# A change to a kernel

A Trainium2 kernel in Tile. Each change is traced through the code before it is run; then its result is given, and at the end why.

## The inputs

From the reference program:

~~~python
kernel_name = 'mk_decoder_postln_d4_seqx_r8_2b7f1e'
~~~

The reference program's inputs, by name, type and shape:

~~~text
x: float32 [8, 56, 256]
ctx_512: float32 [8, 1500, 64]
L0_attn_Wq: float32 [256, 2048]
L0_attn_Wk: float32 [256, 1024]
L0_attn_Wv: float32 [256, 1024]
L0_attn_Wg: float32 [256, 8]
L0_attn_Wc: float32 [2048, 256]
L0_attn_bc: float32 [256]
L0_xattn_Wq: float32 [2048, 256]
L0_xattn_w_kc_q: float32 [16, 128, 192]
L0_xattn_w_kc_kv: float32 [16, 128, 64]
L0_xattn_W_qr: float32 [16, 192, 64]
L0_xattn_W_kr: float32 [16, 64, 64]
L0_xattn_Wo: float32 [256, 2048]
L0_ffn_w_router: float32 [256, 128]
L0_ffn_w_gate: float32 [256, 1024]
L0_ffn_w_up: float32 [256, 1024]
L0_ffn_w_down: float32 [128, 256]
L0_ffn_amplitudes: float32 [128, 8, 2]
L0_ffn_expert_scale: float32 [128]
L0_ffn_shared_w_gate: float32 [256, 256]
L0_ffn_shared_w_up: float32 [256, 256]
L0_ffn_shared_w_down: float32 [256, 256]
L1_attn_q_weight: float32 [256, 256]
L1_attn_k_weight: float32 [256, 256]
L1_attn_v_weight: float32 [256, 256]
L1_attn_o_weight: float32 [256, 256]
L1_attn_q_bias: float32 [256]
L1_attn_k_bias: float32 [256]
L1_attn_v_bias: float32 [256]
L1_attn_o_bias: float32 [256]
L1_xattn_Wq: float32 [256, 256]
L1_xattn_Wkv_expand: float32 [512, 64]
L1_xattn_Wout: float32 [256, 256]
L1_ffn_router_w: float32 [16, 256]
L1_ffn_router_bias: float32 [16]
L1_ffn_Wu: float32 [16, 256, 128]
L1_ffn_Wg: float32 [16, 256, 128]
L1_ffn_Wd: float32 [16, 128, 256]
L1_ffn_Su: float32 [1, 256, 256]
L1_ffn_Sg: float32 [1, 256, 256]
L1_ffn_Sd: float32 [1, 256, 256]
L2_attn_q_w: float32 [256, 256]
L2_attn_kv_w: float32 [128, 256]
L2_attn_c_w: float32 [256, 256]
L2_xattn_Wq: float32 [2048, 256]
L2_xattn_w_kc_q: float32 [16, 128, 192]
L2_xattn_w_kc_kv: float32 [16, 128, 64]
L2_xattn_W_qr: float32 [16, 192, 64]
L2_xattn_W_kr: float32 [16, 64, 64]
L2_xattn_Wo: float32 [256, 2048]
L2_ffn_gate_w: float32 [8, 256]
L2_ffn_w_gate: float32 [8, 128, 256]
L2_ffn_w_up: float32 [8, 128, 256]
L2_ffn_w_down: float32 [8, 256, 128]
L2_ffn_sh_gate: float32 [256, 256]
L2_ffn_sh_up: float32 [256, 256]
L2_ffn_sh_down: float32 [256, 256]
L2_ffn_se_gate_w: float32 [1, 256]
L3_attn_norm_w: float32 [256]
L3_attn_wq: float32 [2048, 256]
L3_attn_wk: float32 [2048, 256]
L3_attn_wv: float32 [2048, 256]
L3_attn_wo: float32 [256, 2048]
L3_attn_qA: float32 [16, 256]
L3_attn_qB: float32 [2048, 16]
L3_attn_kA: float32 [16, 256]
L3_attn_kB: float32 [2048, 16]
L3_attn_vA: float32 [16, 256]
L3_attn_vB: float32 [2048, 16]
L3_attn_oA: float32 [16, 2048]
L3_attn_oB: float32 [256, 16]
L3_xattn_Wq: float32 [2048, 256]
L3_xattn_w_kc_q: float32 [16, 128, 192]
L3_xattn_w_kc_kv: float32 [16, 128, 64]
L3_xattn_W_qr: float32 [16, 192, 64]
L3_xattn_W_kr: float32 [16, 64, 64]
L3_xattn_Wo: float32 [256, 2048]
L3_ffn_router_w: float32 [8, 256]
L3_ffn_wg: float32 [8, 256, 176]
L3_ffn_wu: float32 [8, 256, 176]
L3_ffn_wd: float32 [8, 176, 256]
L3_ffn_sg: float32 [256, 352]
L3_ffn_su: float32 [256, 352]
L3_ffn_sd: float32 [352, 256]
~~~

## The kernel

This version passes the check below. Parts that the changes do not touch are left out, as marked.

~~~python
from contextlib import ExitStack, contextmanager
import numpy as np
import concourse.bass as bass
import concourse.tile as tile
from concourse import bass_isa, mybir
from concourse._compat import with_exitstack
F32 = mybir.dt.float32
U32 = mybir.dt.uint32
AF = mybir.ActivationFunctionType
ALU = mybir.AluOpType
AX = mybir.AxisListType
PSUM = bass.MemoryType.PSUM
NB, S, D = 8, 56, 256
T = NB * S
TT = 112
NT = T // TT
L, DC = 1500, 64
LC, NLC = 125, 12
HL = L // 2
NQ = 16 * S
NP = NQ // 2
WCOLS = 1024
NEG = -1.0e30
LN_EPS = 1e-5
ROUND = 12582912.0
CONST_COLS = {}
def _consts():
    f = np.float32
    parts = {}
    parts["ident"] = np.eye(128, dtype=f)
    t = np.arange(TT)
    same = (t[:, None] // S) == (t[None, :] // S)
    upto = t[None, :] <= t[:, None]
    parts["m_causal"] = np.where(same & upto, 0.0, NEG).astype(f)
    parts["m_causal_t"] = np.ascontiguousarray(parts["m_causal"].T)
    parts["m_block"] = np.where(same, 0.0, NEG).astype(f)
    parts["cumsum"] = (same & (t[:, None] <= t[None, :])).astype(f)
    p = np.arange(128)
    parts["hm8"] = (p[:, None] // 8 == np.arange(16)[None, :]).astype(f)
    parts["hm16"] = (p[:, None] // 16 == np.arange(8)[None, :]).astype(f)
    parts["iota"] = np.broadcast_to(np.arange(128, dtype=f), (128, 128))
    parts["ones"] = np.ones((128, 128), f)
    def tables(n, dim):
        inv = (f(1.0) / f(10000.0) ** (np.arange(0, dim, 2, dtype=f) / f(dim))).astype(f)
        ang = (np.arange(n, dtype=f)[:, None] * inv[None, :]).astype(f)
        return np.sin(ang).astype(f), np.cos(ang).astype(f)
    sin, cos = (np.repeat(a, 2, axis=-1) for a in tables(S, 192))
    parts["xq_cos"] = np.concatenate([cos[:, :96].T, cos[:, 96:].T], axis=1)
    parts["xq_sin"] = np.concatenate([sin[:, 96:].T, -sin[:, :96].T], axis=1)
    sin, cos = tables(S, 16)
    pair = (p % 16) // 2
    parts["r2_cos"] = cos[:, pair].T
    parts["r2_sin"] = sin[:, pair].T * np.where(p % 2 == 0, -1.0, 1.0).astype(f)[:, None]
    half = 64
    theta = (f(1.0) / f(10000.0) ** (np.arange(half, dtype=f) / f(half))).astype(f)
    ang = (np.arange(S, dtype=f)[:, None] * theta[None, :]).astype(f)
    ang = np.concatenate([ang, ang], axis=-1)
    parts["r3_cos"] = np.cos(ang).astype(f).T
    parts["r3_sin"] = np.sin(ang).astype(f).T * np.where(p < half, -1.0, 1.0).astype(f)[:, None]
    cols, at = [], 0
    for name, a in parts.items():
        rows = np.zeros((128, a.shape[1]), f)
# ... lines 63 to 66 left out
    sin, cos = (np.repeat(a, 2, axis=-1) for a in tables(L, DC))
    sin = sin * np.where(np.arange(DC) < DC // 2, -1.0, 1.0).astype(f)
    def chunked(a):
        return a.reshape(2, NLC // 2, LC, DC).transpose(2, 1, 0, 3).reshape(LC, NLC * DC)
    rope = np.concatenate([chunked(cos), chunked(sin)], axis=1)
    return np.concatenate(cols, axis=1).astype(f), rope.astype(f)
CONSTS, KV_ROPE = _consts()
def _rows(a):
    n = a.shape[0] // 128
    return a.reshape(n, 128, -1).transpose(1, 0, 2).reshape(128, -1)
def _beside(*arrays):
    out = []
    for a in arrays:
        a = np.asarray(a)
        a = a.reshape(a.shape[0], -1)
        if a.shape[0] < 128:
            a = np.concatenate([a, np.zeros((128 - a.shape[0], a.shape[1]), a.dtype)])
        out.append(a)
    return np.ascontiguousarray(np.concatenate(out, axis=1))
def _groups(a, n):
    k, m = a.shape[0] // 128, a.shape[1]
    return a.reshape(k, 128, m // n, n).transpose(1, 2, 0, 3).reshape(128, -1)
def _pack(i):
# ... lines 90 to 138 left out
    q, kv = i[p + "q_w"], i[p + "kv_w"]
    k = np.repeat(kv[:64].reshape(4, 1, 16, D), 4, axis=1).reshape(D, D)
    def swapped(a):
        return a.reshape(D // 2, 2, D)[:, ::-1].reshape(D, D)
    w["l2a_1"] = _beside(*[_rows(a.T) for a in (q, swapped(q), k, swapped(k))])
    w["l2a_2"] = _beside(_rows(kv[64:].T), _rows(i[p + "c_w"].T))
    p = "L2_ffn_"
    for n, k in (("g", "w_gate"), ("u", "w_up")):
        w[f"l2f_{n}"] = _groups(i[p + k].reshape(1024, D).T, 512)
    w["l2f_d"] = i[p + "w_down"].transpose(2, 0, 1).reshape(128, -1)
    w["l2f_1"] = _beside(_rows(i[p + "sh_gate"].T), _rows(i[p + "sh_up"].T))
    w["l2f_2"] = _beside(
        _rows(i[p + "sh_down"].T), _rows(i[p + "gate_w"].T), _rows(np.broadcast_to(i[p + "se_gate_w"].T, (D, 128)))
    )
    p = "L3_attn_"
    for n in "qkv":
        w[f"l3a_{n}"] = _groups(i[p + "w" + n].T, 512)
    w["l3a_o"] = _rows(i[p + "wo"].T)
    def spread(blocks, axis):
        out = []
        for n, a in enumerate(blocks):
            out.append(a)
            if n < 2:
                out.append(np.zeros_like(a))
        return np.concatenate(out, axis=axis)
    w["l3a_b"] = spread([i[p + k].T for k in ("qB", "kB", "vB")], 0)
    w["l3a_a"] = _beside(
        _rows(spread([i[p + k].T for k in ("qA", "kA", "vA")], 1)), _rows(i[p + "norm_w"][:, None]),
        _rows(i[p + "oA"].T), i[p + "oB"].T,
    )
# ... lines 169 to 171 left out
    w["l3f_d"] = i[p + "wd"].reshape(8, 2, 88, D).transpose(2, 0, 1, 3).reshape(88, -1)
    w["l3f_1"] = _rows(i[p + "sg"])
    w["l3f_2"] = _rows(i[p + "su"])
    w["l3f_3"] = i[p + "sd"].reshape(4, 88, D).transpose(1, 0, 2).reshape(88, -1)
    w["l3f_t"] = _rows(i[p + "router_w"].T)
    w["consts"] = CONSTS
    w["kv_rope"] = KV_ROPE
    return {k: np.ascontiguousarray(v) for k, v in w.items()}
STEP = {"l0x_c": 768, "l2x_c": 768, "l0x_r": 768, "l2x_r": 768, "l3x_r": 768, "l3f_g": 704, "l3f_u": 704}
class Decoder:
    def __init__(self, ctx, tc, ins, out):
        self.tc, self.nc, self.ins, self.out = tc, tc.nc, ins, out
        pool = lambda name, bufs, **k: ctx.enter_context(tc.tile_pool(name=name, bufs=bufs, **k))
# ... lines 185 to 188 left out
        self.C = self.cpool.tile([128, CONSTS.shape[1]], F32, name="consts")
        nc.scalar.dma_start(self.C, ins["consts"])
        self.X = self.cpool.tile([TT, NT, D], F32, name="X")
        nc.sync.dma_start(self.X, ins["x"])
        self.xT = self.cpool.tile([128, 2, T], F32, name="xT")
        self.kv = self.cpool.tile([LC, NB, NLC // 2, 2, DC], F32, name="kv_tok")
        self.loaded = {}
        self.ident = self.const("ident")
        self.ones = self.const("ones")
    def const(self, name):
        at, rows, cols = CONST_COLS[name]
        return self.C[:rows, at : at + cols]
    @contextmanager
    def psum(self, twos, ones):
        with ExitStack() as ctx:
            pool = lambda name, bufs: ctx.enter_context(self.tc.tile_pool(name=name, bufs=bufs, space=PSUM))
            self.ps2, self.ps1 = pool("ps2", twos), pool("ps1", ones)
            rest = 8 - 2 * twos - ones
            self.psa = pool("psa", rest) if rest else None
            yield
    def bank2(self, name):
        return self.ps2.tile([128, 2, 512], F32, tag="ps2", name=name)
    def bank(self, name):
        return self.ps1.tile([128, 512], F32, tag="ps1", name=name)
    def load(self, *names):
        for name in names:
# ... lines 215 to 221 left out
            for at in range(0, cols, step):
                n = min(step, cols - at)
                t = self.wpool.tile([128, width], F32, tag=tag, bufs=bufs, name=name)
# ... lines 225 to 227 left out
    def parts(self, name):
        return self.loaded.pop(name)
    def fields(self, name, *cols):
        (t,), at, out = self.parts(name), 0, []
        for c in cols:
            out.append(t[:, at : at + c])
            at += c
        assert at == t.shape[1], (name, at, t.shape)
        return out
    def heads(self, name, n=128):
        parts = [t.rearrange("p (c m) -> p c m", c=2) for t in self.parts(name)]
        per = parts[0].shape[2] // n
        return lambda c, j: parts[j // per][:, c, j % per * n : (j % per + 1) * n]
    def heads_of(self, part):
        return [part[:, k * 512 : (k + 1) * 512].rearrange("p (c n) -> p c n", c=2) for k in range(2)]
    def rowsets(self, name, n):
        parts = self.parts(name)
        per = parts[0].shape[1] // n
        return lambda j: parts[j // per][:, j % per * n : (j % per + 1) * n]
    def mm(self, out, terms):
        for n, (lhsT, rhs) in enumerate(terms):
            self.nc.tensor.matmul(out, lhsT, rhs, start=n == 0, stop=n == len(terms) - 1)
    def tok(self, t):
        return slice(t * TT, (t + 1) * TT)
    def transpose_x(self, src, dst, scale=None):
        nc = self.nc
        for c in range(2):
            ps = self.bank("ps_xT")
            for t in range(NT):
                nc.tensor.transpose(ps[:, self.tok(t)], src[:, t, c * 128 : (c + 1) * 128], self.ident[:TT, :TT])
            if scale is None:
                nc.scalar.copy(dst[:, c, :], ps[:, :T])
            else:
                nc.scalar.mul(dst[:, c, :], ps[:, :T], scale[:, c : c + 1])
    def rsqrt(self, v, eps, name):
        nc = self.nc
        a, r, e = (self.small.tile([TT, NT], F32, tag=f"rs{n}", name=f"{name}{n}") for n in range(3))
        nc.vector.tensor_scalar_add(a, v, eps)
        nc.scalar.activation(r, a, AF.Sqrt)
        nc.vector.reciprocal(r, r)
        nc.vector.tensor_tensor(e, a, r, ALU.mult)
        nc.vector.tensor_tensor(e, e, r, ALU.mult)
        nc.vector.tensor_scalar(e, e, -0.5, 1.5, ALU.mult, ALU.add)
        nc.vector.tensor_tensor(r, r, e, ALU.mult)
        return r
    def finish(self, terms_of, twice=False, last=False):
        mv = self.moments()
        for t in range(NT):
            self.add(mv, t, terms_of(t), twice)
        self.norm(mv, last)
    def moments(self):
        return self.small.tile([TT, NT, 2], F32, tag="mv", name="mv")
    def add(self, mv, t, terms, twice=False):
        nc, X = self.nc, self.X
        ps = self.bank("ps_y")
        self.mm(ps[:TT, :D], terms)
        if twice:
            nc.vector.scalar_tensor_tensor(X[:, t, :], X[:, t, :], 2.0, ps[:TT, :D], ALU.mult, ALU.add)
        else:
            nc.vector.tensor_tensor(X[:, t, :], X[:, t, :], ps[:TT, :D], ALU.add)
        st = self.small.tile([TT, 6], F32, tag="st", name="st")
        nc.vector.bn_stats(st, X[:, t, :])
        nc.vector.bn_aggr(mv[:, t, :], st)
    def norm(self, mv, last=False):
        nc, X = self.nc, self.X
        r = self.rsqrt(mv[:, :, 1], LN_EPS, "rstd")
        for t in range(NT):
            nc.vector.tensor_scalar(X[:, t, :], X[:, t, :], mv[:, t, 0:1], r[:, t : t + 1], ALU.subtract, ALU.mult)
        if last:
            nc.sync.dma_start(self.out, X)
        else:
            self.transpose_x(X, self.xT)
    def expanded(self, pool, n):
        sel = pool.tile([n, n, 128], F32, name="sel")
        self.nc.vector.tensor_copy(sel, self.ident[:n, :n].unsqueeze(2).to_broadcast([n, n, 128]))
        return sel
    def context(self):
# ... lines 305 to 308 left out
        for k in range(2):
            t = self.wpool.tile([128, WCOLS], F32, tag="w", bufs=16, name="kv_tab")
            nc.scalar.dma_start(t[:LC, :n], self.ins["kv_rope"][:, k * n : (k + 1) * n])
            tab.append(t[:LC, :n].rearrange("p (c d) -> p c d", d=DC))
        for b in range(NB):
            raw = self.wpool.tile([128, WCOLS], F32, tag="w", bufs=16, name="raw")[:LC, :n]
            raw = raw.rearrange("p (c d) -> p c d", d=DC)
            nc.scalar.dma_start(raw, self.ins["ctx"][:, b].rearrange("p c u d -> p (c u) d"))
            rot = self.wpool.tile([128, WCOLS], F32, tag="w", bufs=16, name="rot")[:LC, :n]
# ... lines 318 to 322 left out
    def l0_attn(self):
        nc, tc, ident = self.nc, self.tc, self.ident
        wq, wk, wv = (self.heads(f"l0a_{n}") for n in "qkv")
# ... lines 326 to 329 left out
        with tc.tile_pool(name="l0a", bufs=2) as pool:
            yT = pool.tile([128, 16, T], F32, bufs=1, name="yT")
# ... lines 332 to 336 left out
            z = pool.tile([TT, 32], F32, bufs=1, name="z")
            nc.vector.tensor_scalar_add(z, ps[:TT, :32], 6.906768)
            e = pool.tile([TT, 32], F32, bufs=1, name="e")
# ... lines 340 to 342 left out
            lg = pool.tile([TT, NT, 8], F32, bufs=1, name="lg")
# ... lines 344 to 347 left out
            by_tok = pool.tile([TT, NT, 8], F32, bufs=1, name="by_tok")
# ... lines 349 to 352 left out
            by_head = pool.tile([8, T], F32, bufs=1, name="by_head")
            nc.scalar.copy(by_head, ps[:8, :T])
            maskT = self.const("m_causal_t").unsqueeze(1).to_broadcast([TT, NT, TT])
            for h in range(8):
# ... lines 357 to 359 left out
                q = pool.tile([128, 2, T], F32, name="q")
# ... lines 361 to 363 left out
                k = pool.tile([128, T], F32, name="k")
# ... lines 365 to 371 left out
                v = pool.tile([TT, NT, 128], F32, name="v")
# ... lines 373 to 375 left out
                dec = pool.tile([TT, NT, TT], F32, name="dec")
# ... lines 377 to 385 left out
                a = pool.tile([TT, NT, 2, TT], F32, name="a")
# ... lines 387 to 397 left out
                rec = pool.tile([TT, 8], F32, name="rec")
                nc.vector.tensor_scalar_add(rec, nps[:TT, :8], 1e-6)
                nc.vector.reciprocal(rec, rec)
                y = pool.tile([TT, 8, 128], F32, name="y")
# ... lines 402 to 411 left out
    def xattn(self, n):
        nc, tc = self.nc, self.tc
        qrT, krT = self.rowsets(f"l{n}x_r", 192), self.rowsets(f"l{n}x_k", DC)
        kckv, wo = self.rowsets(f"l{n}x_v", DC), self.rowsets(f"l{n}x_o", D)
        with tc.tile_pool(name="xa", bufs=1) as outer:
            wm = outer.tile([128, 8, D], F32, name="wm")
            qa = outer.tile([128, NB * NQ], F32, name="qa")
            with tc.tile_pool(name="xq", bufs=2) as pool:
                wqk = pool.tile([128, 2, 16, 2, DC], F32, bufs=1, name="wqk")
# ... lines 421 to 439 left out
            with tc.tile_pool(name="xs", bufs=1) as pool:
                self.x_tiles(pool, qa, wm)
    def x_queries(self, n, pool, wqk, qa):
        nc, xT = self.nc, self.xT
        def by_batch(a):
            return a.rearrange("p (b s) -> p b s", b=NB)
        flat = qa.rearrange("p (b o n) -> p b o n", b=NB, o=2)
        def out(h, ps):
            n0, n1 = h // 2 * S, (h // 2 + 1) * S
            for a, b, at in ((0, NP, 0),) if h % 2 == 0 else ((0, 256, 64), (256, 320, -256), (320, NP, 0)):
                a, b = max(a, n0), min(b, n1)
                if a < b:
                    nc.scalar.copy(flat[:, :, h % 2, a + at : b + at], by_batch(ps)[:, :, a - n0 : b - n0])
        if n == 3:
            wq = self.rowsets(f"l{n}x_q", 256)
            kcq = [a.rearrange("p (q h k) -> p q h k", q=2, h=4) for a in self.parts(f"l{n}x_c")]
            m2 = pool.tile([128, 16, DC], F32, bufs=1, name="m2")
# ... lines 457 to 463 left out
            m3 = pool.tile([128, 2, 16, 2, DC], F32, bufs=1, name="m3")
# ... lines 465 to 477 left out
        wq, kcq = self.heads(f"l{n}x_q"), self.rowsets(f"l{n}x_c", 192)
        def table(name):
            return self.const(name).rearrange("p (a s) -> p a s", a=2).unsqueeze(2).to_broadcast([96, 2, NB, S])
        cos, sin = table("xq_cos"), table("xq_sin")
        def rotated(h):
            ps = self.bank("ps_qh")
            self.mm(ps[:, :T], [(wq(c, h), xT[:, c, :]) for c in range(2)])
            qh = pool.tile([128, T], F32, name="qh")
# ... lines 486 to 490 left out
            rope = pool.tile([96, 2, T], F32, bufs=3, name="rope")
            turn = pool.tile([96, 2, T], F32, name="turn")
# ... lines 493 to 506 left out
    def x_tiles(self, pool, qa, wm):
        nc, tc, ident, kv = self.nc, self.tc, self.ident, self.kv
        HC, QL = NLC // 2, HL // 2
        NI, G0, G1 = 7, 256, NP - 256
        mv = self.moments()
        kvTs, sums, groups, accs, es = {}, {}, {}, {}, {}
        def pe(*args, **kw):
            tc.keep_in_program_order(nc.tensor.matmul(*args, **kw))
        def turn(out, of, m):
            tc.keep_in_program_order(nc.tensor.transpose(out, of, ident[:m, :m]))
        def columns(b):
            kvTs[b] = pool.tile([128, 2, QL], F32, bufs=2, name="kvT")
            sums[b] = pool.tile([128, 8], F32, bufs=3, name="sums")
            for u in range(2):
                ps = self.bank("ps_kvT")
                for c in range(3):
                    turn(ps[:, c * LC : (c + 1) * LC], kv[:, b, 3 * u + c].rearrange("p u d -> p (u d)"), LC)
                nc.scalar.copy(kvTs[b][:, u, :], ps[:, :QL])
        def scores(n):
            b, i = divmod(n, NI)
            at = b * NQ + (0, 1, 4, 5, 2, 3, 6)[i] * 128
            sc = pool.tile([128, 2, HL], F32, bufs=3, name="sc")
            tops = pool.tile([128, 4], F32, bufs=3, name="tops")
            for u in range(2):
                ps = self.bank2("ps_sc")
                for half in range(2):
                    rows = slice(half * DC, (half + 1) * DC)
                    pe(ps[:, half, :QL], qa[rows, at : at + 128], kvTs[b][rows, u, :], start=True, stop=True)
                nc.vector.tensor_scalar(
                    sc[:, :, u * QL : (u + 1) * QL], ps[:, :, :QL], 1.0, None, ALU.mult, ALU.max, accum_out=tops[:, u : u + 1]
                )
            nc.vector.tensor_scalar(tops[:, 2:3], tops[:, 0:1], tops[:, 1:2], -1.0, ALU.max, ALU.mult)
            es[n] = sc.rearrange("p u n -> p (u n)"), tops
        def weights(n):
            b, i = divmod(n, NI)
            e, tops = es[n]
            nc.scalar.activation(e, e, AF.Exp, bias=tops[:, 2:3], accum_out=sums[b][:, i : i + 1])
        def turned(n):
            b, i = divmod(n, NI)
            e, _ = es.pop(n)
            g, k = divmod(i, 4)
            if k == 0:
                groups[b, g] = pool.tile([LC, NLC, 2 * (G1 if g else G0)], F32, name=f"pT{g}")
            pT = groups[b, g]
            for a in range(3):
                ps = self.bank("ps_eT")
                for c in range(4):
                    l0 = (4 * a + c) * LC
                    turn(ps[:LC, c * 128 : (c + 1) * 128], e[:, l0 : l0 + LC], 128)
                (nc.vector.tensor_copy if a == 1 else nc.scalar.copy)(
                    pT[:, 4 * a : 4 * a + 4, k * 128 : (k + 1) * 128], ps[:LC].rearrange("p (c q) -> p c q", c=4)
                )
        def gather(b, g, part):
            n = G1 if g else G0
            if (b, 0) not in accs:
                accs[b, 0] = self.psa.tile([128, 512], F32, name="ps_acc")
            acc, pT = accs[b, 0], groups[b, g]
            for k in range(4 * part, 4 * part + 4):
                a, c = divmod(k, HC)
                for odd in range(2):
                    pe(
                        acc[odd * DC : (odd + 1) * DC, g * G0 : g * G0 + n], kv[:, b, c, a, :],
                        pT[:, k, odd * n : (odd + 1) * n], start=k == 0, stop=k == NLC - 1,
                    )
        def divided(b):
            s, acc = sums.pop(b), accs.pop((b, 0))
            nc.vector.reciprocal(s[:, :7], s[:, :7])
            num = pool.tile([128, NP], F32, name="num")
# ... lines 575 to 588 left out
        def output(t):
            cc = qa[:, t * 2 * NQ : (t * 2 + 1) * NQ].rearrange("p (j n) -> p j n", n=TT)
            self.add(mv, t, [(cc[:, j, :], wm[:, j, :]) for j in range(8)])
# ... lines 592 to 615 left out
    def router(self, pool, w, n, k, eps=0.0, bias=None, best_of_scores=False):
        nc, xT, ident = self.nc, self.xT, self.ident
        small = lambda name, *shape: pool.tile([TT, *shape], F32, bufs=1, name=name)
        ps = self.bank("ps_lg")
# ... lines 620 to 623 left out
        mx, r = small("mx", NT), small("r", NT)
        wide = lambda a: a.unsqueeze(2).to_broadcast([TT, NT, n])
# ... lines 626 to 635 left out
        i8 = pool.tile([TT, NT, 8], U32, bufs=1, name="i8")
# ... lines 637 to 653 left out
        ps = self.bank("ps_comb")
        for t in range(NT):
            nc.tensor.transpose(ps[:n, self.tok(t)], e[:, t, :], ident[:TT, :TT])
        comb = pool.tile([n, T], F32, bufs=1, name="comb")
        nc.scalar.copy(comb, ps[:n, :T])
        return comb
    def glu(self, pool, out, gate, up, factor=None):
        nc, m = self.nc, out.shape[0]
        ps = self.bank2("ps_glu")
        for j, w in enumerate((gate, up)):
            self.mm(ps[:m, j, :T], [(w(c), self.xT[:, c, :]) for c in range(2)])
        act = pool.tile([128, T], F32, name="act")[:m]
# ... lines 666 to 673 left out
    def l0_ffn(self):
# ... lines 675 to 678 left out
        amp, scale = self.fields("l0f_t", 16, 1)
        wr, sg, su, sd = (a.rearrange("p (c n) -> p c n", c=2) for a in (wr, sg, su, sd))
        with tc.tile_pool(name="l0f", bufs=2) as pool:
            comb = self.router(pool, wr, 128, 4, eps=1e-8, best_of_scores=True)
            sq = pool.tile([128, 8, 2], F32, bufs=1, name="sq")
            nc.vector.tensor_tensor(sq.rearrange("p k c -> p (k c)"), amp, amp, ALU.mult)
            mix = pool.tile([128, 8], F32, bufs=1, name="mix")
            nc.vector.tensor_reduce(mix, sq, AX.X, ALU.add)
            tot = pool.tile([128, 1], F32, bufs=1, name="mtot")
# ... lines 688 to 691 left out
            wide = pool.tile([128, 8, 128], F32, bufs=1, name="mixw")
            nc.vector.tensor_copy(wide, mix.unsqueeze(2).to_broadcast([128, 8, 128]))
            h = pool.tile([128, 8, T], F32, bufs=1, name="h0")
# ... lines 695 to 698 left out
            hs = pool.tile([128, 2, T], F32, bufs=1, name="hs0")
# ... lines 700 to 705 left out
    def l1_ffn(self):
# ... lines 707 to 712 left out
        with tc.tile_pool(name="l1f", bufs=2) as pool:
            comb = self.router(pool, wr, 16, 2, bias=bias)
            sel = self.expanded(pool, 16)
            h = pool.tile([128, 18, T], F32, bufs=1, name="h1")
# ... lines 717 to 725 left out
    def l2_ffn(self):
# ... lines 727 to 732 left out
        with tc.tile_pool(name="l2f", bufs=2) as pool:
# ... lines 734 to 737 left out
            sig = pool.tile([128, T], F32, bufs=1, name="sig")
            nc.scalar.activation(sig, ps[:, :T], AF.Sigmoid)
            h = pool.tile([128, 10, T], F32, bufs=1, name="h2")
# ... lines 741 to 750 left out
    def l3_ffn(self):
# ... lines 752 to 756 left out
        with tc.tile_pool(name="l3f", bufs=2) as pool:
            comb = self.router(pool, wr, 8, 2, eps=1e-20, best_of_scores=True)
            sel = self.expanded(pool, 8)
            h = pool.tile([88, 20, T], F32, bufs=1, name="h3")
# ... lines 761 to 769 left out
    def softmax8(self, pool, ps, scale, sums):
        nc = self.nc
        view = ps[:TT, :, :T].rearrange("p u (j k) -> p u j k", k=TT)
        mx = pool.tile([TT, 2, 4], F32, name="smx")
        nc.vector.tensor_reduce(mx, view, AX.X, ALU.max)
        e = pool.tile([TT, 8, TT], F32, name="prob")
        e4 = e.rearrange("p (u j) k -> p u j k", u=2)
        nc.vector.tensor_tensor(e4, view, mx.unsqueeze(3).to_broadcast([TT, 2, 4, TT]), ALU.subtract)
        nc.scalar.activation(e, e, AF.Exp, scale=scale)
        nc.vector.tensor_reduce(sums, e, AX.X, ALU.add)
        return e
    def transposed8(self, pool, e):
        nc = self.nc
        ps = self.bank2("ps_pT")
        for j in range(8):
            nc.tensor.transpose(ps[:TT, j // 4, (j % 4) * TT : (j % 4 + 1) * TT], e[:, j, :], self.ident[:TT, :TT])
        eT = pool.tile([TT, 8, TT], F32, name="probT")
        nc.scalar.copy(eT.rearrange("p (u j) k -> p u (j k)", u=2), ps[:TT, :, :T])
        return eT
    def small_heads(self, pool, qT, kT, v, dk, mask, scale, vcol, oT):
        nc, ident = self.nc, self.ident
        hm = self.const(f"hm{dk}")
        o = pool.tile([TT, NT, D], F32, bufs=1, name="o")
        mask = mask.unsqueeze(1).to_broadcast([TT, 4, TT])
        for g in range(D // dk // 8):
            ch, base = g * 8 * dk // 128, (g * 8) % (128 // dk)
            km = pool.tile([128, 8, T], F32, bufs=1, name="km")
# ... lines 797 to 799 left out
            for t in range(NT):
# ... lines 801 to 806 left out
                rec = pool.tile([TT, 8], F32, name="srec")
# ... lines 808 to 819 left out
    def qdq(self, pool, out, x, s, name):
        nc = self.nc
        r = pool.tile(list(s.shape), F32, bufs=1, name="r" + name)
        nc.vector.reciprocal(r, s)
        nc.vector.tensor_tensor(out, x, r.unsqueeze(2).to_broadcast(list(x.shape)), ALU.mult)
        nc.vector.tensor_scalar(out, out, ROUND, ROUND, ALU.add, ALU.subtract)
        nc.vector.tensor_scalar(out, out, 7.0, -8.0, ALU.min, ALU.max)
        nc.vector.tensor_tensor(out, out, s.unsqueeze(2).to_broadcast(list(x.shape)), ALU.mult)
    def decompose(self, pool, src, res, cb):
        nc = self.nc
        G = T // 32
        tile_ = lambda name, n: pool.tile([128, n], F32, bufs=1, name=name)
        x = src.rearrange("p c (g k) -> p (c g) k", k=32)
        y = res.rearrange("p c (g k) -> p (c g) k", k=32)
        lo, mid, cmax = tile_("lo", 2 * G), tile_("mid", 2 * G), tile_("cmax", 2 * G)
# ... lines 835 to 838 left out
        wide = mid.unsqueeze(2).to_broadcast([128, 2 * G, 32])
        nc.gpsimd.tensor_copy(cb.rearrange("p c (g k) -> p (c g) k", k=32), wide)
        nc.vector.tensor_tensor(y, x, wide, ALU.subtract)
        nc.vector.tensor_reduce(cmax, y, AX.X, ALU.max, apply_absolute_value=True)
# ... lines 843 to 855 left out
    def l1_attn(self):
        nc, tc, ident = self.nc, self.tc, self.ident
# ... lines 858 to 861 left out
        with tc.tile_pool(name="l1a", bufs=2) as pool:
            dT = pool.tile([128, 4, 2, D], F32, bufs=1, name="dT")
            with tc.tile_pool(name="l1w", bufs=1) as wp:
                s = wp.tile([128, 8], F32, name="ws")
                dq = wp.tile([128, 8, D], F32, name="dq")
# ... lines 867 to 879 left out
            res = pool.tile([128, 2, T], F32, bufs=1, name="res")
            cb = pool.tile([128, 2, T], F32, bufs=1, name="cb")
            self.decompose(pool, self.xT, res, cb)
            qk = []
            for m, b in ((0, bq), (1, bk)):
# ... lines 885 to 891 left out
                d = pool.tile([128, 2, T], F32, bufs=1, name=f"qk{m}")
# ... lines 893 to 895 left out
            def by_token(m, t, bias, res, cb):
                return (
                    [(res[:, c, self.tok(t)], dT[:, m, c, :]) for c in range(2)]
                    + [(cb[:, c, self.tok(t)], wT(m, c)) for c in range(2)]
                    + [(self.ones[:1, :TT], bias[:1, :])]
                )
            v = pool.tile([TT, NT, D], F32, bufs=1, name="v1")
# ... lines 903 to 906 left out
            oT = pool.tile([128, 2, T], F32, bufs=1, name="oT1")
            self.small_heads(pool, qk[0], qk[1], v, 8, self.const("m_block"), 8.0**-0.5, lambda h: 8 * h, oT)
            res2 = pool.tile([128, 2, T], F32, bufs=1, tag="res", name="res2")
            cb2 = pool.tile([128, 2, T], F32, bufs=1, tag="cb", name="cb2")
            self.decompose(pool, oT, res2, cb2)
            self.finish(lambda t: by_token(3, t, bo, res2, cb2))
    def l1_xattn(self):
        nc, tc, xT = self.nc, self.tc, self.xT
        wq, wo = self.fields("l1x_1", 512, 512)
        wk, wv, cT = self.fields("l1x_2", D, D, T)
        wq, wo = (a.rearrange("p (c n) -> p c n", c=2) for a in (wq, wo))
        with tc.tile_pool(name="l1x", bufs=2) as pool:
            q = pool.tile([128, 2, T], F32, bufs=1, name="q")
            k = pool.tile([128, 2, T], F32, bufs=1, name="k")
# ... lines 921 to 927 left out
            v = pool.tile([TT, NT, D], F32, bufs=1, name="v")
# ... lines 929 to 932 left out
            oT = pool.tile([128, 2, T], F32, bufs=1, name="oT")
            self.small_heads(pool, q, k, v, 16, self.const("m_causal"), 0.25, lambda h: 16 * h, oT)
            self.finish(lambda t: [(oT[:, c, self.tok(t)], wo[:, c, :]) for c in range(2)])
    def l2_attn(self):
# ... lines 937 to 939 left out
        wv, wo = self.fields("l2a_2", 128, 512)
        wv, wo = (a.rearrange("p (c n) -> p c n", c=2) for a in (wv, wo))
        tab = [self.const(n).unsqueeze(1).to_broadcast([128, NB, S]) for n in ("r2_cos", "r2_sin")]
        with tc.tile_pool(name="l2a", bufs=2) as pool:
            qk = []
            for m in range(2):
                d = [pool.tile([128, 2, T], F32, bufs=1, name=f"qk{m}{j}") for j in range(2)]
                for j in range(2):
                    ps = self.bank2("ps_qk2")
                    for o in range(2):
                        at = slice(o * 128, (o + 1) * 128)
                        self.mm(ps[:, o, :T], [(w4[2 * m + j][:, c, at], xT[:, c, :]) for c in range(2)])
                        view = lambda a: a.rearrange("p (b s) -> p b s", b=NB)
                        nc.vector.tensor_tensor(view(d[j][:, o, :]), view(ps[:, o, :T]), tab[j], ALU.mult)
                nc.gpsimd.tensor_tensor(d[0], d[0], d[1], ALU.add)
                qk.append(d[0])
            v = pool.tile([TT, NT, 64], F32, bufs=1, name="v2")
            ps = self.bank("ps_v2")
            for t in range(NT):
                self.mm(ps[:TT, t * 64 : (t + 1) * 64], [(xT[:, c, self.tok(t)], wv[:, c, :]) for c in range(2)])
            nc.scalar.copy(v.rearrange("p t d -> p (t d)"), ps[:TT, : NT * 64])
            oT = pool.tile([128, 2, T], F32, bufs=1, name="oT2")
            self.small_heads(pool, qk[0], qk[1], v, 16, self.const("m_causal"), 0.25, lambda h: h // 4 * 16, oT)
            self.finish(lambda t: [(oT[:, c, self.tok(t)], wo[:, c, :]) for c in range(2)])
    def l3_attn(self):
        nc, tc, ident, X = self.nc, self.tc, self.ident, self.X
        wq, wk, wv = (self.heads(f"l3a_{n}") for n in "qkv")
        wo, lb = self.rowsets("l3a_o", D), self.rowsets("l3a_b", 128)
        la, nw, oa, ob = self.fields("l3a_a", 160, 2, 256, D)
        la = la.rearrange("p (c n) -> p c n", c=2)
        oa = oa.rearrange("p (h n) -> p h n", h=16)
        with tc.tile_pool(name="l3a", bufs=2) as pool:
            yT = pool.tile([128, 16, T], F32, bufs=1, name="yT")
            hT = pool.tile([128, 2, T], F32, bufs=1, name="hT")
            low = pool.tile([80, T], F32, bufs=1, name="low")
            lowo = pool.tile([16, T], F32, bufs=1, name="lowo")
            with tc.tile_pool(name="l3n", bufs=1) as np_:
                hx = np_.tile([TT, NT, D], F32, name="hx")
                ss = np_.tile([TT, NT], F32, name="ss")
# ... lines 979 to 982 left out
                for t in range(NT):
                    nc.vector.tensor_scalar_mul(hx[:, t, :], X[:, t, :], r[:, t : t + 1])
                self.transpose_x(hx, hT, scale=nw)
            ps = self.bank("ps_low")
            self.mm(ps[:80, :T], [(la[:, c, :], hT[:, c, :]) for c in range(2)])
            nc.scalar.mul(low, ps[:80, :T], 1.0 / 16.0)
            cos = self.const("r3_cos").unsqueeze(1).to_broadcast([128, 2 * NB, S])
            sin = self.const("r3_sin").unsqueeze(1).to_broadcast([128, 2 * NB, S])
            cos4 = self.const("r3_cos").unsqueeze(1).unsqueeze(1).to_broadcast([128, 2, NB, S])
            mask = self.const("m_causal").unsqueeze(1).to_broadcast([TT, NT, TT])
            for pair in range(8):
                pps = self.bank2("ps_p")
                vv, qks = [], []
                for i in range(2):
                    h = 2 * pair + i
                    ps = self.bank2("ps_qk3")
                    for j, w in enumerate((wq, wk)):
                        lo = slice(32 * j, 32 * j + 16)
                        self.mm(ps[:, j, :T], [(w(c, h), hT[:, c, :]) for c in range(2)] + [(lb(h)[lo, :], low[lo, :])])
                    sw = pool.tile([128, 2, T], F32, bufs=1, name="sw")
                    nc.scalar.copy(sw[:64], ps[64:, :, :T])
                    nc.scalar.copy(sw[64:], ps[:64, :, :T])
                    qk = pool.tile([128, 2, T], F32, name="qk3")
                    nc.vector.tensor_tensor(
                        qk.rearrange("p j (b s) -> p j b s", b=NB), ps[:, :, :T].rearrange("p j (b s) -> p j b s", b=NB),
                        cos4, ALU.mult,
                    )
                    flat = sw.rearrange("p j (b s) -> p (j b) s", b=NB)
                    nc.gpsimd.tensor_tensor(flat, flat, sin, ALU.mult)
                    nc.gpsimd.tensor_tensor(qk, qk, sw, ALU.add)
                    qks.append(qk)
                    ps = self.bank("ps_v3")
                    for t in range(NT):
                        self.mm(
                            ps[:TT, t * 128 : (t + 1) * 128],
                            [(hT[:, c, self.tok(t)], wv(c, h)) for c in range(2)] + [(low[64:80, self.tok(t)], lb(h)[64:80, :])],
                        )
                    v = pool.tile([TT, NT, 128], F32, bufs=3, name="v3")
                    nc.scalar.copy(v.rearrange("p t d -> p (t d)"), ps[:TT])
                    vv.append(v)
                    nc.tensor.matmul(pps[:TT, i, :T], ident[:TT, :TT], mask, start=True, stop=False)
                    for t in range(NT):
                        nc.tensor.matmul(
                            pps[:TT, i, self.tok(t)], qk[:, 0, self.tok(t)], qk[:, 1, self.tok(t)],
                            start=False, stop=t == NT - 1,
                        )
                rec = pool.tile([TT, 8], F32, name="rec3")
                e = self.softmax8(pool, pps, 128.0**-0.5, rec)
                nc.vector.reciprocal(rec, rec)
                nc.gpsimd.tensor_tensor(e, e, rec.unsqueeze(2).to_broadcast([TT, 8, TT]), ALU.mult)
                eT = self.transposed8(pool, e)
                ps = self.bank2("ps_y3")
                for i in range(2):
                    for t in range(NT):
                        self.mm(ps[:, i, self.tok(t)], [(vv[i][:, t, :], eT[:, i * NT + t, :])])
                nc.scalar.copy(yT[:, 2 * pair : 2 * pair + 2, :], ps[:, :, :T])
            ps = self.bank("ps_lowo")
            self.mm(ps[:16, :T], [(oa[:, h, :], yT[:, h, :]) for h in range(16)])
            nc.scalar.mul(lowo, ps[:16, :T], 1.0 / 16.0)
            self.finish(
                lambda t: [(yT[:, h, self.tok(t)], wo(h)) for h in range(16)] + [(lowo[:, self.tok(t)], ob[:16, :])],
                twice=True,
            )
STEPS = (
# ... lines 1047 to 1055 left out
    ("l3_attn", "l3a_a l3a_b l3a_q l3a_k l3a_v l3a_o"),
# ... lines 1057 to 1060 left out
def decoder_kernel(ctx: ExitStack, tc: tile.TileContext, ins, out, steps=STEPS):
    d = Decoder(ctx, tc, ins, out)
    d.load(*steps[0][1].split())
    for n, (step, _) in enumerate(steps):
        cross = step.startswith("xattn")
        with d.psum(*((2, 3) if cross else (3, 2))):
            if n == 0:
                d.transpose_x(d.X, d.xT)
                d.context()
            if n + 1 < len(steps):
                d.load(*steps[n + 1][1].split())
            if cross:
                d.xattn(int(step[-1]))
            else:
                getattr(d, step)()
    return d
def kernel(**inputs):
    import concourse.bacc as _bacc
    from concourse.bass_utils import run_bass_kernel_spmd as _run
    arrays = _pack({k: np.asarray(v) for k, v in inputs.items()})
    nc = _bacc.Bacc("TRN2", target_bir_lowering=False, num_devices=1)
    ins = {k: nc.dram_tensor(f"in_{k}", a.shape, mybir.dt.from_np(a.dtype), kind="ExternalInput").ap() for k, a in arrays.items()}
    out = nc.dram_tensor("out_dram", (TT, NT, D), F32, kind="ExternalOutput").ap()
    with tile.TileContext(nc) as tc:
        decoder_kernel(tc, ins, out)
    r = _run(nc, [{f"in_{k}": a for k, a in arrays.items()}], core_ids=[0])
    return np.asarray(r.results[0]["out_dram"]).transpose(1, 0, 2).reshape(NB, S, D)
~~~

## The check

Each version is built for the chip and then run in the instruction-level simulator with its race detector on. The run must end, and the outputs must be finite and agree with the reference within bounds. A version can fail by a data race, a semaphore race, a deadlock, NaN or inf, wrong values, a read of memory that it has not written, or a refusal by the build. The simulator fills memory that was never written with NaN and refuses most reads of bytes that still belong to an earlier tile. Tile gives a tile its slot at its first write; tiles of one tag take their slots in the order in which the code first writes them, while other ready work may be reordered; a deadlock over slots is found when the kernel is built.

## Change 1, to the kernel above

~~~diff
--- before.py
+++ after.py
@@ -5,6 +5,7 @@
 from concourse import bass_isa, mybir
 from concourse._compat import with_exitstack
 F32 = mybir.dt.float32
+BF16 = mybir.dt.bfloat16
 U32 = mybir.dt.uint32
 AF = mybir.ActivationFunctionType
 ALU = mybir.AluOpType
@@ -21,6 +22,7 @@
 NP = NQ // 2
 WCOLS = 1024
 NEG = -1.0e30
+MASKED = -(2.0**100)
 LN_EPS = 1e-5
 ROUND = 12582912.0
 CONST_COLS = {}
@@ -36,6 +38,7 @@
     parts["m_block"] = np.where(same, 0.0, NEG).astype(f)
     parts["cumsum"] = (same & (t[:, None] <= t[None, :])).astype(f)
     p = np.arange(128)
+    parts["m_later"] = np.where((np.arange(S)[None, :] > p[:, None] % 64) & (p[:, None] % 64 < S), MASKED, 0.0).astype(f)
     parts["hm8"] = (p[:, None] // 8 == np.arange(16)[None, :]).astype(f)
     parts["hm16"] = (p[:, None] // 16 == np.arange(8)[None, :]).astype(f)
     parts["iota"] = np.broadcast_to(np.arange(128, dtype=f), (128, 128))
@@ -154,18 +157,12 @@
     for n in "qkv":
         w[f"l3a_{n}"] = _groups(i[p + "w" + n].T, 512)
     w["l3a_o"] = _rows(i[p + "wo"].T)
-    def spread(blocks, axis):
-        out = []
-        for n, a in enumerate(blocks):
-            out.append(a)
-            if n < 2:
-                out.append(np.zeros_like(a))
-        return np.concatenate(out, axis=axis)
-    w["l3a_b"] = spread([i[p + k].T for k in ("qB", "kB", "vB")], 0)
-    w["l3a_a"] = _beside(
-        _rows(spread([i[p + k].T for k in ("qA", "kA", "vA")], 1)), _rows(i[p + "norm_w"][:, None]),
-        _rows(i[p + "oA"].T), i[p + "oB"].T,
-    )
+    low = np.zeros((128, 9 * D), np.float32)
+    for n, k in enumerate("qkvo"):
+        a, b = i[p + k + "A"], i[p + k + "B"].T
+        low[32 * n : 32 * n + 16] = np.concatenate((a, b) if k == "o" else (b, a), axis=1)
+    w["l3a_l"] = low[:, : 8 * D]
+    w["l3a_a"] = _beside(low[:, 8 * D :], _rows(i[p + "norm_w"][:, None]))
     p = "L3_ffn_"
     for n, k in (("g", "wg"), ("u", "wu")):
         w[f"l3f_{n}"] = _groups(i[p + k].transpose(1, 0, 2).reshape(D, -1), 352)
@@ -963,16 +960,49 @@
             self.finish(lambda t: [(oT[:, c, self.tok(t)], wo[:, c, :]) for c in range(2)])
     def l3_attn(self):
         nc, tc, ident, X = self.nc, self.tc, self.ident, self.X
-        wq, wk, wv = (self.heads(f"l3a_{n}") for n in "qkv")
-        wo, lb = self.rowsets("l3a_o", D), self.rowsets("l3a_b", 128)
-        la, nw, oa, ob = self.fields("l3a_a", 160, 2, 256, D)
-        la = la.rearrange("p (c n) -> p c n", c=2)
-        oa = oa.rearrange("p (h n) -> p h n", h=16)
+        w = {n: self.parts(f"l3a_{n}") for n in "qkvo"}
+        wide = self.rowsets("l3a_l", 128)
+        narrow, nw = self.fields("l3a_a", D, 2)
+        R = 64 + S
+        def own(u):
+            return slice(0, 64) if u == 0 else slice(64, R)
+        def cols(b):
+            return slice(b * S, b * S + (64 if b % 2 == 0 else S))
+        def pe(*args, **kw):
+            tc.keep_in_program_order(nc.tensor.matmul(*args, **kw))
+        def summed(out, terms):
+            for n, (lhsT, rhs) in enumerate(terms):
+                pe(out, lhsT, rhs, start=n == 0, stop=n == len(terms) - 1)
+        def merged(k):
+            n = "qkvo".index(k)
+            rows = slice(32 * n, 32 * n + 16)
+            for part, t in enumerate(w[k]):
+                for half in range(2):
+                    ps = self.bank("ps_low")
+                    if k == "o":
+                        for j in range(2):
+                            self.mm(ps[:, j * D : (j + 1) * D], [(wide(4 * part + 2 * half + j)[rows], narrow[rows])])
+                    else:
+                        for j in range(4):
+                            at = slice(j * 128, (j + 1) * 128)
+                            self.mm(ps[:, at], [(narrow[rows, half * 128 : (half + 1) * 128], wide(4 * part + j)[rows])])
+                    to = t[:, half * 512 : (half + 1) * 512]
+                    nc.vector.scalar_tensor_tensor(to, ps, 1.0 / 16.0, to, ALU.mult, ALU.add)
+        for k in "qkv":
+            merged(k)
+        def head(k, c, h):
+            return w[k][h // 4][:, c * 512 + h % 4 * 128 : c * 512 + (h % 4 + 1) * 128]
         with tc.tile_pool(name="l3a", bufs=2) as pool:
             yT = pool.tile([128, 16, T], F32, bufs=1, name="yT")
             hT = pool.tile([128, 2, T], F32, bufs=1, name="hT")
-            low = pool.tile([80, T], F32, bufs=1, name="low")
-            lowo = pool.tile([16, T], F32, bufs=1, name="lowo")
+            V = pool.tile([128, NB, 8, 128], F32, bufs=1, name="V")
+            E = [pool.tile([128, NT, 2, 64], F32, bufs=1, name=f"E{n}") for n in range(2)]
+            for e in E:
+                nc.gpsimd.memset(e[:, :, :, S:], 0.0)
+            idb = pool.tile([128, 128], BF16, bufs=1, name="idb")
+            nc.vector.tensor_copy(idb, ident)
+            later = pool.tile([128, S], BF16, bufs=1, name="later")
+            nc.vector.tensor_copy(later, self.const("m_later"))
             with tc.tile_pool(name="l3n", bufs=1) as np_:
                 hx = np_.tile([TT, NT, D], F32, name="hx")
                 ss = np_.tile([TT, NT], F32, name="ss")
@@ -983,66 +1013,90 @@
                 for t in range(NT):
                     nc.vector.tensor_scalar_mul(hx[:, t, :], X[:, t, :], r[:, t : t + 1])
                 self.transpose_x(hx, hT, scale=nw)
-            ps = self.bank("ps_low")
-            self.mm(ps[:80, :T], [(la[:, c, :], hT[:, c, :]) for c in range(2)])
-            nc.scalar.mul(low, ps[:80, :T], 1.0 / 16.0)
-            cos = self.const("r3_cos").unsqueeze(1).to_broadcast([128, 2 * NB, S])
+            cos4 = self.const("r3_cos").unsqueeze(1).unsqueeze(1).to_broadcast([128, 2, NB, S])
             sin = self.const("r3_sin").unsqueeze(1).to_broadcast([128, 2 * NB, S])
-            cos4 = self.const("r3_cos").unsqueeze(1).unsqueeze(1).to_broadcast([128, 2, NB, S])
-            mask = self.const("m_causal").unsqueeze(1).to_broadcast([TT, NT, TT])
-            for pair in range(8):
-                pps = self.bank2("ps_p")
-                vv, qks = [], []
+            qks, soft, ets = {}, {}, {}
+            def products(h):
+                ps = self.bank2("ps_qk3")
+                for j, k in enumerate("qk"):
+                    summed(ps[:, j, :T], [(head(k, c, h), hT[:, c, :]) for c in range(2)])
+                sw = pool.tile([128, 2, T], F32, name="sw")
+                nc.scalar.copy(sw[:64], ps[64:, :, :T])
+                nc.scalar.copy(sw[64:], ps[:64, :, :T])
+                qk = qks[h] = pool.tile([128, 2, T], F32, bufs=4, name="qk3")
+                view = lambda a: a.rearrange("p j (b s) -> p j b s", b=NB)
+                nc.vector.tensor_tensor(view(qk), view(ps[:, :, :T]), cos4, ALU.mult)
+                flat = sw.rearrange("p j (b s) -> p (j b) s", b=NB)
+                nc.vector.tensor_tensor(flat, flat, sin, ALU.mult)
+                nc.gpsimd.tensor_tensor(qk, qk, sw, ALU.add)
+            def values(b):
+                ps = self.bank2("ps_v3")
+                for part in range(4):
+                    wv = w["v"][part].rearrange("p (c x y n) -> p c x y n", c=2, x=2, y=2)
+                    for i in range(2):
+                        rows, at = (own(0), cols(b)) if i == 0 and b % 2 == 0 else (slice(64 * i, 64 * i + S), slice(b * S, b * S + S))
+                        summed(ps[rows, part // 2, part % 2 * D : (part % 2 + 1) * D], [(hT[:, c, at], wv[:, c, :, i, :]) for c in range(2)])
+                to = V[:, b].rearrange("p (z x) n -> p z (x n)", z=2)
+                if b % 2 == 0:
+                    nc.scalar.copy(to[:R], ps[:R])
+                else:
+                    nc.scalar.copy(to[:S], ps[:S])
+                    nc.vector.tensor_copy(to[64:R], ps[64:R])
+            def scores(n):
+                ps = self.bank("ps_s3")
+                pe(ps[:, :T], idb, later.unsqueeze(1).to_broadcast([128, 8, S]), start=True, stop=False)
                 for i in range(2):
-                    h = 2 * pair + i
-                    ps = self.bank2("ps_qk3")
-                    for j, w in enumerate((wq, wk)):
-                        lo = slice(32 * j, 32 * j + 16)
-                        self.mm(ps[:, j, :T], [(w(c, h), hT[:, c, :]) for c in range(2)] + [(lb(h)[lo, :], low[lo, :])])
-                    sw = pool.tile([128, 2, T], F32, bufs=1, name="sw")
-                    nc.scalar.copy(sw[:64], ps[64:, :, :T])
-                    nc.scalar.copy(sw[64:], ps[:64, :, :T])
-                    qk = pool.tile([128, 2, T], F32, name="qk3")
-                    nc.vector.tensor_tensor(
-                        qk.rearrange("p j (b s) -> p j b s", b=NB), ps[:, :, :T].rearrange("p j (b s) -> p j b s", b=NB),
-                        cos4, ALU.mult,
-                    )
-                    flat = sw.rearrange("p j (b s) -> p (j b) s", b=NB)
-                    nc.gpsimd.tensor_tensor(flat, flat, sin, ALU.mult)
-                    nc.gpsimd.tensor_tensor(qk, qk, sw, ALU.add)
-                    qks.append(qk)
-                    ps = self.bank("ps_v3")
+                    qk = qks.pop(2 * n + i)
                     for t in range(NT):
-                        self.mm(
-                            ps[:TT, t * 128 : (t + 1) * 128],
-                            [(hT[:, c, self.tok(t)], wv(c, h)) for c in range(2)] + [(low[64:80, self.tok(t)], lb(h)[64:80, :])],
-                        )
-                    v = pool.tile([TT, NT, 128], F32, bufs=3, name="v3")
-                    nc.scalar.copy(v.rearrange("p t d -> p (t d)"), ps[:TT])
-                    vv.append(v)
-                    nc.tensor.matmul(pps[:TT, i, :T], ident[:TT, :TT], mask, start=True, stop=False)
-                    for t in range(NT):
-                        nc.tensor.matmul(
-                            pps[:TT, i, self.tok(t)], qk[:, 0, self.tok(t)], qk[:, 1, self.tok(t)],
-                            start=False, stop=t == NT - 1,
-                        )
-                rec = pool.tile([TT, 8], F32, name="rec3")
-                e = self.softmax8(pool, pps, 128.0**-0.5, rec)
-                nc.vector.reciprocal(rec, rec)
-                nc.gpsimd.tensor_tensor(e, e, rec.unsqueeze(2).to_broadcast([TT, 8, TT]), ALU.mult)
-                eT = self.transposed8(pool, e)
+                        for u in range(2):
+                            b = 2 * t + u
+                            pe(
+                                ps[own(u), (2 * t + i) * S : (2 * t + i + 1) * S], qk[:, 0, cols(b)], qk[:, 1, b * S : (b + 1) * S],
+                                start=False, stop=i == 1 and t == NT - 1,
+                            )
+                view = ps[:R, :T].rearrange("p (j k) -> p j k", k=S)
+                mx, sums = pool.tile([128, 8], F32, name="mx3"), pool.tile([128, 8], F32, name="sums3")
+                nc.vector.tensor_reduce(mx[:R], view, AX.X, ALU.max)
+                e = E[n % 2].rearrange("p t i k -> p (t i) k")[:R, :, :S]
+                nc.vector.tensor_tensor(e, view, mx[:R].unsqueeze(2).to_broadcast([R, 8, S]), ALU.subtract)
+                nc.scalar.activation(e, e, AF.Exp, scale=128.0**-0.5)
+                nc.vector.tensor_reduce(sums[:R], e, AX.X, ALU.add)
+                nc.vector.reciprocal(sums[:R], sums[:R])
+                nc.vector.tensor_tensor(e, e, sums[:R].unsqueeze(2).to_broadcast([R, 8, S]), ALU.mult)
+            def turned(n):
+                ps = self.bank("ps_eT")
+                for t in range(NT):
+                    of = E[n % 2][:R, t].rearrange("p i k -> p (i k)")
+                    tc.keep_in_program_order(nc.tensor.transpose(ps[:, t * 128 : t * 128 + R], of, ident[:R, :R]))
+                eT = ets[n] = pool.tile([128, NT, 2, S], F32, name="eT3")
+                of = ps.rearrange("p (t u q) -> p (t u) q", u=2, q=64)[:, :, :S]
+                nc.scalar.copy(eT.rearrange("p t u q -> p (t u) q"), of)
+            def outputs(n):
+                eT = ets.pop(n)
                 ps = self.bank2("ps_y3")
-                for i in range(2):
-                    for t in range(NT):
-                        self.mm(ps[:, i, self.tok(t)], [(vv[i][:, t, :], eT[:, i * NT + t, :])])
-                nc.scalar.copy(yT[:, 2 * pair : 2 * pair + 2, :], ps[:, :, :T])
-            ps = self.bank("ps_lowo")
-            self.mm(ps[:16, :T], [(oa[:, h, :], yT[:, h, :]) for h in range(16)])
-            nc.scalar.mul(lowo, ps[:16, :T], 1.0 / 16.0)
-            self.finish(
-                lambda t: [(yT[:, h, self.tok(t)], wo(h)) for h in range(16)] + [(lowo[:, self.tok(t)], ob[:16, :])],
-                twice=True,
-            )
+                for b in range(NB):
+                    for i in range(2):
+                        rows = slice(64 * i, 64 * i + S)
+                        pe(ps[:, i, b * S : (b + 1) * S], V[rows, b, n, :], eT[rows, b // 2, b % 2, :], start=True, stop=True)
+                nc.scalar.copy(yT[:, 2 * n : 2 * n + 2, :], ps[:, :, :T])
+            for n in range(10):
+                if n < 8:
+                    products(2 * n)
+                if n == 5:
+                    merged("o")
+                if n >= 2:
+                    turned(n - 2)
+                if n < 8:
+                    products(2 * n + 1)
+                if n < 2:
+                    for b in range(4 * n, 4 * n + 4):
+                        values(b)
+                if n >= 2:
+                    outputs(n - 2)
+                if 1 <= n <= 8:
+                    scores(n - 1)
+            wo = lambda h: w["o"][h // 4][:, h % 4 * D : (h % 4 + 1) * D]
+            self.finish(lambda t: [(yT[:, h, self.tok(t)], wo(h)) for h in range(16)], twice=True)
 STEPS = (
     ("l0_attn", "l0a_t l0a_q l0a_k l0a_v l0a_c"),
     ("xattn0", "l0x_r l0x_k l0x_v l0x_o l0x_q l0x_c"),
@@ -1053,7 +1107,7 @@
     ("l2_attn", "l2a_1 l2a_2"),
     ("xattn2", "l2x_r l2x_k l2x_v l2x_o l2x_q l2x_c"),
     ("l2_ffn", "l2f_2 l2f_1 l2f_g l2f_u l2f_d"),
-    ("l3_attn", "l3a_a l3a_b l3a_q l3a_k l3a_v l3a_o"),
+    ("l3_attn", "l3a_l l3a_a l3a_q l3a_k l3a_v l3a_o"),
     ("xattn3", "l3x_r l3x_k l3x_v l3x_o l3x_c l3x_q"),
     ("l3_ffn", "l3f_t l3f_1 l3f_2 l3f_g l3f_u l3f_3 l3f_d"),
 )
~~~

### Trace

1. Hunks in order.
- `BF16` and `MASKED = -(2.0**100)` are added.
- `m_later`: a new constant [128, 56] in `consts`.
- `_pack`: `l3a_l` [128, 2048] and `l3a_a` [128, 258] replace `l3a_b` and the old `l3a_a`. Block n of "qkvo" lies at partitions 32n..32n+16.
- `merged(k)`: matmuls into `ps_low` (tag ps1, 2 slots), added in place into the weight tiles `w[k]`.
- New SBUF tiles: `V`, `E0`, `E1`, `idb`, `later`, `mx3`, `sums3`, `eT3` (2 slots); `sw` now has 2 slots and `qk3` 4.
- `products`, `values`, `outputs` use `bank2` (3 slots); `scores`, `turned` use `bank`.
- A 10-trip loop, then `finish` without the `lowo` term.
- `STEPS`: `l3a_l l3a_a` are loaded first.

2. Packing. Does `low[32n:32n+16]` fit 9·D = 2304 columns? For q, k, v, `b` = B.T is [16, 2048] (16 heads of 128, as the old `lb(h)` read it) and `a` is [16, 256]. For o, `a` = oA is [16, 2048] (the old `_rows(oA.T)` gave 256 columns) and `b` is [16, 256]. Both sum to 2304. `fields("l3a_a", D, 2)` asserts 258, and `_beside` gives 256 + 2.

3. `merged`, values. `_groups(..., 512)` with k=2 gives parts of [c, 512], four heads each. For q, half = c and `ps[:, at]` = A[:, half chunk].T @ B.T[:, head 4·part+j], the layout of `t[:, half*512:]`. For o, each 1024-column part holds four heads of 256; head `4*part + 2*half + j` lands at column half·512 + j·256. The factor 1/16 equals the old `nc.scalar.mul(low, ..., 1.0 / 16.0)`. All 512 columns are written, each by a single `start=True` matmul, which clears bits and leaves earlier data readable. The split into parts is in `load`, which is left out.

4. `merged`, operands. Rows start at 0, 32, 64 and, for o, 96. The Trainium skill, TensorE: Matmul & The Clock Gate, allows row positions 0/32/64/96 taken from the operands' start partition. Within one `ps_low` tile all matmuls share `rows`, so one row tile writes that bank. `scalar_tensor_tensor(to, ps, ..., to)` has one PSUM input and one SBUF input, in place over the same range.

5. `values(b)`. For b=0, i=0: rows 0..64, `cols(0)` = 0..64. For i=1: rows 64..120, columns 0..56. `lhsT` starts at partition 0 with K=128, so these are column tiles. `wv[:, c, :, i, :]` is heads 4·part+2x+i, 256 columns, written at bank part//2, column (part%2)·256 + x·128. In `V[:, b]` that is index 4·(part//2) + 2·(part%2) + x = 2·part + x = pair n. Two groups in one bank: part 0 closes (start, stop) before part 1 starts, and `pe` keeps program order. For even b, rows 0..120 are written and copied. For odd b, the ScalarE copy reads partitions 0..56 and the VectorE copy 64..120, which Tile serialises as two engines in one tile's bank. b=7 reads columns 392..448, in range.

6. `scores(n)`. The bf16 mask matmul writes 128 × 448 with `start=True`; -2^100 is exact in bf16. Score matmuls with `start=False` add on set bits. u=0 writes rows 0..64, u=1 rows 64..120, column block 2t+i, K=128 from partition 0. Rows 56..64 hold scores of the next batch's first queries, unmasked and finite. Largest `cols` for even b: b=6, 336..400. `m_later` row p masks keys above p%64, so key 0 stays open and each sum is at least 1. `stop=True` falls on both u of the last block, which cover disjoint partitions, so each output region is stopped once.

7. `turned(n)`. `E[:R, t]` is [120, 128]; columns 56..64 of each i come from the `memset`, the rest from `scores`. Each transpose writes `ps[:, t*128 : t*128+120]`. The copy reads columns 0..56 and 64..120 of each block, all written. `eT` partition 64i+k holds key k of head i; `eT[rows, t, u]` holds batch 2t+u.

8. Slots. `qk3`: at n=1 heads 0..3 are live (4 slots); `scores(0)` frees 0 and 1 before `products(4)` at n=2, and each later trip repeats this. `E[n%2]`: `turned(n-2)` at trip n reads the parity that `scores(n)` rewrites at trip n+1. `V` is complete after n=1, first read by `outputs(0)` at n=2. `eT3` is consumed in its own trip. Each `bank` and `bank2` tile is read right after its matmuls. The tag w count of 16 against prefetched weights depends on `load`, left out: `l3a_l` has the width of the old `l3a_b`, and it stays live until `merged("o")` at n=5. The matmuls of `merged` use `self.mm`, without `keep_in_program_order`, and wait on loaded weights and ps1 slots, which go in written order.

9. Space in `l3a`, per partition: yT 28672, hT 3584, V 32768, E 4096, sw 7168, qk3 14336, eT3 3584, idb and later about 400, roughly 94.6 KB, with hx 4096 on top. The old pool held about 65 KB. `x_tiles` holds qa 28672, wm 8192, sc 18000, pT0 24576, pT1 18432, kvT 6000, over 100 KB, under the same outer pools. The new pool is smaller than that.

10. `outputs(n)`. The line is `pe(ps[:, i, b*S:(b+1)*S], V[rows, b, n, :], eT[rows, ...])` with `rows = slice(64*i, 64*i+S)`. K=56: i=0 uses the row tile at partition 0, i=1 the row tile at 64. Do two row tiles write one bank? i=0 writes bank 0 of `ps_y3`, i=1 bank 1. The Trainium skill, PSUM — Partial Sum Buffer, forbids different row tiles on the same bank at once, and the index `i` keeps them apart within the tile. Earlier users of those banks are separated by the slot release, which waits for the reader's copy. Each bank gets 8 single matmuls of 56 columns, 448 in all, all read by the copy into `yT`.

11. Row tiles elsewhere. `ps_low` for o (row 96) at n=5 is followed by `turned(3)` in another slot or after a release. The transposes use 120 rows from partition 0 throughout. `finish` reads `w["o"]` after the VectorE update, ordered by tile dependence. The removed `low`, `lowo` and `mask` have no remaining reader; `softmax8` and `transposed8` keep their definitions.

12. Engine neighbours. `tensor_tensor(flat, flat, sin)` moves to VectorE, both inputs starting at partition 0. The GpSimd add and `memset` touch SBUF only. `tensor_copy(to[64:R], ps[64:R])` keeps its partitions.

13. Weighing. No certain fault was found in values, written bytes, slots or banks. Open risks are a build refusal of the stationary operand at partition 96 in `merged("o")`, a slot cycle on tag w through the life of `l3a_l` up to `merged("o")`, and the bookkeeping of the `stop` flags in `scores`. The riskiest new access is the pair of row-tiled writes in `outputs`, closed by `ps[:, i, b * S : (b + 1) * S]`. The forecast is a pass.

Verdict before the run: it passes the check (chance of passing: 66 in 100).

### Result

The version passed the check. It also gave the right result on a Trainium2 chip.

## Why change 1 passed

A near version deadlocked:

~~~text
DeadlockException: Deadlock detected!
Tile l3a_o_8855 (needed by I-8856, InstDMACopy from kernel.py::222) is waiting for a slot of tag 'w' of pool 'weights' (bufs=16); all of that tag's slots are held by l3a_a_8825, l3a_k_8835, l3a_k_8837, l3a_k_8839, l3a_k_8841, l3a_l_8823, l3a_o_8851, l3a_o_8853, l3a_q_8827, l3a_q_8829, l3a_q_8831, l3a_q_8833, l3a_v_8843, l3a_v_8845, l3a_v_8847, l3a_v_8849.
Tile ps_low_9324 (needed by I-9325, InstMatmult from kernel.py::246) is waiting for a slot of tag 'ps1' of pool 'ps1' (bufs=2); all of that tag's slots are held by ps_low_9316, ps_low_9320.
[cut]
~~~

From that version to this one:

~~~diff
--- before.py
+++ after.py
@@ -974,5 +974,6 @@
             for n, (lhsT, rhs) in enumerate(terms):
                 pe(out, lhsT, rhs, start=n == 0, stop=n == len(terms) - 1)
-        for n, k in enumerate("qkvo"):
+        def merged(k):
+            n = "qkvo".index(k)
             rows = slice(32 * n, 32 * n + 16)
             for part, t in enumerate(w[k]):
@@ -988,4 +989,6 @@
                     to = t[:, half * 512 : (half + 1) * 512]
                     nc.vector.scalar_tensor_tensor(to, ps, 1.0 / 16.0, to, ALU.mult, ALU.add)
+        for k in "qkv":
+            merged(k)
         def head(k, c, h):
             return w[k][h // 4][:, c * 512 + h % 4 * 128 : c * 512 + (h % 4 + 1) * 128]
@@ -1080,4 +1083,6 @@
                 if n < 8:
                     products(2 * n)
+                if n == 5:
+                    merged("o")
                 if n >= 2:
                     turned(n - 2)
~~~

The tightest place is tag `w`, with 16 slots. At 1024 columns a tile, the step's weights come to 19 tiles: 2 for `l3a_l` (2048 columns), 1 for `l3a_a`, and 4 each for q, k, v and o. The message lists 16 holders: `l3a_a`, one `l3a_l` tile, four each of q, k and v, and two of o. The first `l3a_l` tile, heads 0 to 7, has its last reader in the merge of the second o part and is already released. The third o tile, `l3a_o_8855`, therefore waits for a release.

Slots of `ps1` go out in written order. In the near version, `for n, k in enumerate("qkvo")` put the o merges before every ps1 tile of the step outside the merges. `ps_low_9316` and `ps_low_9320` hold both slots, the two halves of the third o part, the first merge whose weight tile is not loaded, so their `scalar_tensor_tensor` cannot run. The q, k and v tiles are released only after matmuls that read `hT`, which `transpose_x` writes through `ps_xT`, also of tag ps1. That closes the cycle; it follows from the code and the message.

The passing version merges only "qkv" up front and calls `merged("o")` under `if n == 5:`. By then `values` (trips 0 and 1) has finished with the four v tiles, and `products` with heads 0 to 3 of q and k, so the last three o tiles get slots. The chip run was also right.

The trace in hindsight. On step 6: the matmuls with `stop=True` write only the last column block, and those that write the other seven blocks carry no `stop=True`, which did no harm. Step 8 touched the deciding place but left it open: it deferred the tag `w` count to the left-out `load`, although step 3's four parts per weight, with `l3a_l` and `l3a_a`, give 19 tiles against 16 slots. It named the life of `l3a_l` as the risk, not the `ps_low` tiles of the late o merges competing with `ps_xT` for ps1. Its remark that the `merged` matmuls wait on loaded weights and ps1 slots was not followed into a cycle test. Steps 3 and 9 also rested on left-out lines. The result settles the operand at partition 96, the `stop` flags in `scores`, the space total and the tag `w` cycle.

To carry over. When a step's weight tiles outnumber the slots of their tag, find which tiles load late and check that the PSUM tiles whose readers wait on them do not take slots, in written order, ahead of the work that releases the earlier weights.
